# Ordering of the GpSimd stream: neighbour gathers, cutting of the next graph's features into bf16 parts, and the handover of those parts to the Vector engine

A Trainium2 kernel in raw Bass, reviewed for correctness before it was run.

## The reference

~~~python
import numpy as np
import jax
import jax.numpy as jnp
def _softmax(x, axis=-1):
    return jax.nn.softmax(x, axis=axis)
def _gelu(x):
    return jax.nn.gelu(x, approximate=True)
def _silu(x):
    return jax.nn.silu(x)
def _sigmoid(x):
    return jax.nn.sigmoid(x)
def _layernorm(x, axis=-1, eps=1e-5):
    m = jnp.mean(x, axis=axis, keepdims=True)
    v = jnp.var(x, axis=axis, keepdims=True)
    return (x - m) / jnp.sqrt(v + eps)
def _scatter_add(tgt, idx, src, axis=0):
    return tgt.at[idx].add(src)
def _segment_sum(src, seg, n):
    return jax.ops.segment_sum(src, seg, n)
kernel_name = 'mk_adj_resnorm_d1_adj_256_bc86ed'
def setup_inputs(seed: int = 0):
    np.random.seed(seed)
    _w = jnp.asarray
    def _rec_inputs():
        import jax
        import jax.numpy as jnp
        _gk = jax.random.key(seed)
        x = -0.0005146 + 1 * jax.random.normal(jax.random.fold_in(_gk, 1), (8, 2048, 256), jnp.float32)
        _a = jax.random.bernoulli(jax.random.fold_in(_gk, 2), 0.00390625, (8, 2048, 2048))
        _a = jnp.logical_or(_a, jnp.swapaxes(_a, -1, -2))
        _a = jnp.logical_or(_a, jnp.eye(2048, dtype=bool))
        adj = _a.astype(jnp.int32)
        return x, adj
    x, adj = _rec_inputs()
    def _L0_gnn_setup():
        import jax, jax.numpy as jnp
        import numpy as np
        B, N, C, OUT, S = (4, 2048, 256, 256, 25)
        DENSITY = 0.008
        key = jax.random.key(seed)
        kA, kX, kW = jax.random.split(key, 3)
        A = jax.random.bernoulli(kA, DENSITY, (B, N, N)).astype(jnp.int32)
        X = jax.random.normal(kX, (B, N, C), dtype=jnp.float32)
        W = jax.random.normal(kW, (2 * C, OUT), dtype=jnp.float32) * np.float32(1.0 / np.sqrt(2 * C))
        b = jnp.zeros((OUT,), dtype=jnp.float32)
        return {'A': A, 'X': X, 'W': W, 'b': b}
    _L0_gnn_all = _L0_gnn_setup()
    _L0_gnn_in = {k: v for k, v in _L0_gnn_all.items() if k in ('W', 'b', )}
    del _L0_gnn_all
    return {
        "x": x,
        "adj": adj,
        "L0_gnn_W": _L0_gnn_in["W"],
        "L0_gnn_b": _L0_gnn_in["b"],
    }
def reference(x, adj, L0_gnn_W, L0_gnn_b):
    import jax
    import jax.numpy as jnp
    def _L0_gnn_ref(A, X, W, b):
        import jax, jax.numpy as jnp
        import numpy as np
        B, N, C, OUT, S = (4, 2048, 256, 256, 25)
        DENSITY = 0.008
        mask = A != 0
        neg_inf = jnp.float32(-jnp.inf)
        pri = -jnp.arange(N, dtype=jnp.float32)
        scores = jnp.where(mask, pri, neg_inf)
        vals, idx = jax.lax.top_k(scores, S)
        valid = vals > neg_inf
        feats = jax.vmap(lambda x, i: x[i])(X, idx)
        feats = jnp.where(valid[..., None], feats, neg_inf)
        agg = feats.max(axis=2)
        degree = mask.sum(axis=-1)
        agg = jnp.where((degree <= S)[..., None], jnp.maximum(agg, 0.0), agg)
        h = jnp.concatenate([X, agg], axis=-1)
        out = jax.nn.relu(jnp.einsum('bnf,fo->bno', h, W) + b)
        return out
    x = _layernorm(x + _L0_gnn_ref(adj, x, L0_gnn_W, L0_gnn_b), axis=-1)
    return x
_drawn_inputs = setup_inputs
def setup_inputs(seed=0):
    import zlib
    import numpy as np
    out = dict(_drawn_inputs(seed))
    spreads = {'L0_gnn_b': (0.0, 0.1)}
    factors = {}
    for name, (base, spread) in spreads.items():
        noise = np.random.default_rng([zlib.crc32(name.encode()), seed]).standard_normal(out[name].shape)
        drawn = base * np.exp(spread * noise) if base else spread * noise
        out[name] = jnp.asarray(drawn.astype(out[name].dtype))
    for name, factor in factors.items():
        out[name] = (out[name] * factor).astype(out[name].dtype)
    return out
~~~

## The kernel before

This version deadlocked:

~~~text
DeadlockException: Deadlock detected!
simulate(): machine quiescent with 6 timeline(s) still parked — deadlock:
  core 0 I-10349: parked on SemWait { wait: SyncWait { sync_type: semaphore, id: 174, ant_name: Some("xp_ready"), wait_mode: sem_ge_reg, wait_value: None, wait_reg: Some("PE_tmp_10346") }, receive_overhead_ns: 12 }
  core 0 I-12084: parked on SemWait { wait: SyncWait { sync_type: semaphore, id: 173, ant_name: Some("parts_done"), wait_mode: sem_ge_reg, wait_value: None, wait_reg: Some("SP_tmp_151") }, receive_overhead_ns: 0 }
  core 0 I-12122: parked on SemWait { wait: SyncWait { sync_type: semaphore, id: 174, ant_name: Some("xp_ready"), wait_mode: sem_ge_reg, wait_value: None, wait_reg: Some("Pool_tmp_1216") }, receive_overhead_ns: 8 }
  core 0 I-4634: parked on SemWait { wait: SyncWait { sync_type: semaphore, id: 110, ant_name: Some("rows_in0"), wait_mode: sem_ge_reg, wait_value: None, wait_reg: Some("DVE_tmp_4631") }, receive_overhead_ns: 11 }
  core 0 I-6682: parked on SemWait { wait: SyncWait { sync_type: semaphore, id: 163, ant_name: Some("reduced"), wait_mode: sem_ge_reg, wait_value: None, wait_reg: Some("Activation_tmp_6679") }, receive_overhead_ns: 8 }
  core 0 I-6685: parked on DeviceAcquire { device: Engine { engine: Activation, component: WAIT_STAGE }, role: OTHER, parts: DeviceParts { mask: 65535, mode: 0 } }
  Core 0: PL waits for DVE, DVE waits for PL.
  The program has branches, so an instruction said to be still to come may never run.
[cut]
~~~

~~~python
from contextlib import ExitStack
import concourse.bass as bass
from concourse import mybir
from concourse.alu_op_type import AluOpType as ALU
P = 128
S = 25
MADE = 36
TOP = 32
U = 4
PEELED = 3
L = 2
GB = 1
G = 8
RG = -(-G // 8)
EPS = 1e-5
BIG = 3.0e38
CODE = 64
ECAP = 64
ACT = mybir.ActivationFunctionType
F32 = mybir.dt.float32
BF16 = mybir.dt.bfloat16
I32 = mybir.dt.int32
AX_X = mybir.AxisListType.X
AX_XY = mybir.AxisListType.XY
def build(nc: bass.Bass, x: bass.AP, adj: bass.AP, w: bass.AP, bias: bass.AP, out: bass.AP):
    B, N, C = x.shape
    OUT = w.shape[1]
    NT = B * N // P
    KB = N // P
    KC = C // P
    NQ = KB // 4
    W8 = P // 8
    NW = KB * W8
    NCH = L * KB // GB // 4
    TURNS = KB // U
    LAST = NT + 8
    x_rows = x.rearrange("b n c -> (b n) c")
    adj_rows = adj.rearrange("b n m -> (b n) m")
    out_rows = out.rearrange("b n c -> (b n) c")
    with ExitStack() as ctx:
        def sb(name, shape, dt=F32):
            return ctx.enter_context(nc.sbuf_tensor(name, shape, dt))
        def pb(name, shape, dt=F32):
            return ctx.enter_context(nc.psum_tensor(name, shape, dt))
        def sem(name):
            return ctx.enter_context(nc.semaphore(name))
        def sems(name, n):
            return [sem(f"{name}{k}") for k in range(n)]
        ident = sb("ident", [P, P])
        ident_h = sb("ident_h", [P, P], BF16)
        rank_all = sb("rank_all", [P, P], BF16)
        rank_kept = sb("rank_kept", [P, P], BF16)
        half = sb("half", [P, P], BF16)
        rank_bias = sb("rank_bias", [P, GB])
        left_of = sb("left_of", [P, KB, P], BF16)
        spread = sb("spread", [P, KB, P], BF16)
        in_all_row = sb("in_all_row", [P, 1], BF16)
        word_of = sb("word_of", [P, W8 + 1], BF16)
        key_base = sb("key_base", [P, KB, W8])
        bits = sb("bits", [P, 8], I32)
        idx_base = sb("idx_base", [P, NT])
        ones = sb("ones", [P, P])
        zeros = sb("zeros", [P, C])
        eps_sb = sb("eps_sb", [P, 1])
        kept_edge = sb("kept_edge", [P, 1])
        ecap_sb = sb("ecap_sb", [P, 1])
        w_sb = sb("w_sb", [P, 2 * KC, OUT])
        bias_sb = sb("bias_sb", [1, OUT])
        adj_sb = sb("adj_sb", [P, 2, N], I32)
        sign_sb = sb("sign_sb", [P, N], BF16)
        mask = sb("mask", [P, KB, P], BF16)
        left = sb("left", [P, P], BF16)
        kept = sb("kept", [P, KB, P], BF16)
        rank = sb("rank", [P, KB, P], BF16)
        pick = sb("pick", [P, 2, L, KB, P], BF16)
        rest = sb("rest", [P, KB, P], BF16)
        xp = sb("xp", [P, KB, 3, C], BF16)
        xp_next = sb("xp_next", [P, KB, 3, C], BF16)
        x_piece = sb("x_piece", [P, 2, C])
        left_over = sb("left_over", [P, C])
        x_sb = sb("x_sb", [P, U, C])
        key = sb("key", [P, KB, W8])
        words = sb("words", [P, 8 * RG])
        words_i = sb("words_i", [P, 8 * RG], I32)
        shifted = sb("shifted", [P, 8 * RG, 8], I32)
        word_place = sb("word_place", [P, 8 * RG], I32)
        cand = sb("cand", [P, 8 * RG, 8])
        found = sb("found", [P, 8 * RG])
        missing = sb("missing", [P, 8 * RG])
        idx = sb("idx", [P, 2, 8 * RG], I32)
        rows = sb("rows", [P, 2, G + NCH, C])
        crowded = sb("crowded", [P, 4])
        above = sb("above", [P, 4])
        row_max = sb("row_max", [P, C])
        least = sb("least", [P, 1])
        doubt = sb("doubt", [P, 2, U])
        again = sb("again", [1, 2], I32)
        agg = sb("agg", [P, U, C])
        score = sb("score", [P, N], I32)
        score_f = score[:].bitcast(F32)
        top = sb("top", [P, TOP])
        filled = sb("filled", [P, TOP])
        idx_all = sb("idx_all", [P, TOP], I32)
        floor = sb("floor", [P, 2])
        rows_all = sb("rows_all", [P, S, C])
        place = rows_all[:, 0:N // C, :].rearrange("p k c -> p (k c)")
        hT = sb("hT", [P, 2 * KC, P])
        z = sb("z", [P, 2, OUT])
        stats = sb("stats", [P, 6])
        mv = sb("mv", [P, 2, 2])
        std = sb("std", [P, 2])
        scale = sb("scale", [P, 2, 2])
        res = sb("res", [P, 2, OUT])
        ps_pick = [pb(f"ps_pick{k}", [P, 4, C]) for k in range(2)]
        ps_work = [pb(f"ps_work{k}", [P, 4 * P]) for k in range(3)]
        ORDER = ("mask0", "mask1", "hT", "row0", "row1", "row2", "row3", "group0", "group1", "group2", "group3", "y")
        bank = {name: ps_work[k % 3] for k, name in enumerate(ORDER)}
        ps_mask = [bank[f"mask{h}"][:].bitcast(BF16).rearrange("p (k r) -> p k r", k=8) for h in range(2)]
        ps_row = [bank[f"row{q}"][:].rearrange("p (k r) -> p k r", k=4) for q in range(NQ)]
        ps_group = [bank[f"group{q}"][:].rearrange("p (k r) -> p k r", k=4) for q in range(NQ)]
        ps_hT = bank["hT"][:].rearrange("p (k r) -> p k r", k=4)
        ps_y = bank["y"][:, 0:OUT]
        ps_misc = pb("ps_misc", [P, 512])
        n_words = KB * (W8 + 1)
        ps_words = ps_misc[:, 0:n_words].rearrange("p (k w) -> p k w", k=KB)
        ps_left = ps_misc[:, n_words:n_words + P]
        ps_count = ps_misc[:, n_words + P:n_words + P + 1]
        ps_again = ps_misc[0:1, n_words + P + 2:n_words + P + 2 + U]
        adj_in = sems("adj_in", 2)
        piece_in = sems("piece_in", 2)
        x_in = sems("x_in", U)
        w_in = sem("w_in")
        first_in = sem("first_in")
        rows_in = sems("rows_in", 2)
        out_done = sems("out_done", 2)
        constants = sem("constants")
        halves = sem("halves")
        sign_done = sem("sign_done")
        mask_t = sems("mask_t", 2)
        mask_done = sems("mask_done", 2)
        left_sum = sem("left_sum")
        left_done = sem("left_done")
        rank_sum = sems("rank_sum", NQ)
        kept_done = sems("kept_done", NQ)
        code_sum = sems("code_sum", NQ)
        rank_done = sems("rank_done", NQ)
        pick_done = sem("pick_done")
        words_sum = sem("words_sum")
        words_read = sem("words_read")
        chunk_done = sems("chunk_done", NCH)
        chunk_max = sems("chunk_max", NCH)
        zeroed = sem("zeroed")
        idx_ready = sem("idx_ready")
        gather_begun = sem("gather_begun")
        cut_begun = sem("cut_begun")
        redo_begun = sem("redo_begun")
        reduced = sem("reduced")
        doubt_ready = sem("doubt_ready")
        again_sum = sem("again_sum")
        again_ready = sem("again_ready")
        reviewed = sem("reviewed")
        all_adj_in = sem("all_adj_in")
        place_ready = sem("place_ready")
        all_idx_ready = sem("all_idx_ready")
        all_rows_in = sem("all_rows_in")
        all_reduced = sem("all_reduced")
        parts_done = sem("parts_done")
        xp_ready = sem("xp_ready")
        hT_sum = sem("hT_sum")
        hT_done = sem("hT_done")
        y_sum = sem("y_sum")
        residual_done = sem("residual_done")
        std_done = sem("std_done")
        scale_done = sem("scale_done")
        res_done = sem("res_done")
        dve_step = sem("dve_step")
        pool_step = sem("pool_step")
        block = ctx.enter_context(nc.Block())
        def steps(eng, step, last=LAST):
            for s in range(KB):
                step(s // U, s % U, None)
            with eng.Fori(1, B) as g:
                for u in range(U):
                    step(TURNS * g, u, g)
                with eng.Fori(1, TURNS) as k:
                    for u in range(U):
                        step(TURNS * g + k, u, None)
            for s in range(NT, last):
                step(s // U, s % U, None)
        def flat_steps(eng, step, last=LAST):
            for s in range(PEELED * U):
                step(s // U, s % U)
            with eng.Fori(PEELED, NT // U) as i:
                for u in range(U):
                    step(i, u)
            for s in range(NT, last):
                step(s // U, s % U)
        def lagged(i, u, lag):
            if isinstance(i, int):
                t = U * i + u - lag
                return divmod(t, U) if 0 <= t < NT else None
            return i + (u - lag) // U, (u - lag) % U
        def done(eng, sm, t, ago=0):
            if not isinstance(t, int) or t >= ago:
                eng.wait_ge(sm, t - ago + 1)
        def used(i, u):
            return U // 2 * i + u // 2
        @block.sync
        def _(sp):
            sp.dma_start(w_sb[:], w.rearrange("(k p) o -> p k o", p=P)).then_inc(w_in, 16)
            sp.dma_start(bias_sb[:], bias.rearrange("(a o) -> a o", a=1)).then_inc(w_in, 16)
            sp.dma_start(rows_all[:, 0:KB, :], x[0].rearrange("(k p) c -> p k c", p=P)).then_inc(first_in, 16)
            def load_adj(i, u):
                t, b = U * i + u, u % 2
                done(sp, sign_done, t, 2)
                sp.dma_start(adj_sb[:, b, :], adj_rows[bass.ds(t * P, P), :]).then_inc(adj_in[b], 16)
            def load_piece(i, u):
                t, b = U * i + u, u % 2
                done(sp, parts_done, t, 2)
                sp.dma_start(x_piece[:, b, :], x_rows[bass.ds((t + KB) * P, P), :]).then_inc(piece_in[b], 16)
            def load_x(i, u):
                t = U * i + u
                done(sp, residual_done, t, U)
                sp.dma_start(x_sb[:, u, :], x_rows[bass.ds(t * P, P), :]).then_inc(x_in[u], 16)
            def step(i, u, pieces=True):
                if lagged(i, u, 0):
                    load_adj(i, u)
                    if pieces:
                        load_piece(i, u)
                own = lagged(i, u, 6)
                if own:
                    load_x(*own)
            for s in range(PEELED * U):
                step(s // U, s % U)
            with sp.Fori(PEELED, NT // U - TURNS) as i:
                for u in range(U):
                    step(i, u)
            with sp.Fori(NT // U - TURNS, NT // U) as i:
                for u in range(U):
                    step(i, u, False)
            for s in range(NT, NT + 6):
                step(s // U, s % U, False)
        @block.gpsimd
        def _(pool):
            made = 0
            def then(ins):
                nonlocal made
                made += 1
                ins.then_inc(constants, 1)
                pool.wait_ge(constants, made)
            def select(ap, pattern, op, fill, base=0, cm=0):
                then(pool.affine_select(out=ap, in_=ap, pattern=pattern, compare_op=op, fill=fill, base=base,
                                        channel_multiplier=cm))
            for m in (ident, ident_h):
                then(pool.memset(m[:], 0.0))
                select(m[:], [[-1, P]], ALU.not_equal, 1.0, cm=1)
            for m, one, diag in ((rank_all, 1.0, 1.0 - 4 * CODE), (rank_kept, 0.5, 0.5 + CODE)):
                then(pool.memset(m[:], one))
                select(m[:], [[1, P]], ALU.is_ge, 0.0, cm=-1)
                select(m[:], [[-1, P]], ALU.not_equal, diag, cm=1)
            then(pool.memset(half[:], 0.5))
            then(pool.memset(left_of[:], 1.0))
            select(left_of[:], [[-1, KB], [1, P]], ALU.is_gt, 0.0)
            then(pool.memset(spread[:], -1.0))
            select(spread[:], [[-1, KB], [0, P]], ALU.is_equal, 0.0, cm=1)
            then(pool.memset(in_all_row[:], 1.0))
            select(in_all_row[:], [[0, 1]], ALU.is_equal, 0.0, base=-KB, cm=1)
            then(pool.memset(word_of[:, 0:W8], 0.0))
            then(pool.memset(word_of[:, W8:W8 + 1], 1.0))
            for k in range(8):
                select(word_of[:, 0:W8], [[-8, W8]], ALU.not_equal, float(2 ** k), base=-k, cm=1)
            for ap, pattern, base, cm in ((key_base[:], [[-256, NW]], 256 * NW, 0), (bits[:], [[1, 8]], 0, 0),
                                          (idx_base[:], [[N, B], [0, KB]], N, 0),
                                          (rank_bias[:], [[P, GB]], 1, 1)):
                then(pool.iota(ap, pattern=pattern, base=base, channel_multiplier=cm,
                               allow_small_or_imprecise_dtypes=True))
            for ap, value in ((ones[:], 1.0), (zeros[:], 0.0), (eps_sb[:], EPS), (ecap_sb[:], float(ECAP)),
                              (kept_edge[:], S - 4 * CODE - ECAP + 0.5)):
                then(pool.memset(ap, value))
            assert made == MADE, made
            def cut(i, u, k):
                t, b = U * i + u, u % 2
                n = 0
                def then(ins):
                    nonlocal n
                    n += 1
                    ins.then_inc(pool_step, 1)
                    pool.wait_ge(pool_step, n)
                pool.wait_ge(piece_in[b], 16 * (used(i, u) + 1))
                pool.sem_inc(cut_begun, 1)
                part = [xp_next[:, bass.ds(U * k + u, 1), q, :].rearrange("p a c -> p (a c)") for q in range(3)]
                then(pool.tensor_copy(part[0], x_piece[:, b, :]))
                then(pool.tensor_tensor(left_over[:], x_piece[:, b, :], part[0], ALU.subtract))
                then(pool.tensor_copy(part[1], left_over[:]))
                then(pool.tensor_tensor(left_over[:], left_over[:], part[1], ALU.subtract))
                then(pool.tensor_copy(part[2], left_over[:]))
                pool.sem_inc(parts_done, 1)
                pool.sem_clear(pool_step)
            def gather(i, u):
                t, b = U * i + u, u % 2
                done(pool, idx_ready, t)
                done(pool, zeroed, t)
                pool.sem_inc(gather_begun, 1)
                for k in range(G):
                    pool.indirect_dma_start(
                        out=rows[:, b, k, :], out_offset=None, in_=x_rows,
                        in_offset=bass.IndirectOffsetOnAxis(ap=idx[:, b, k:k + 1], axis=0),
                        bounds_check=B * N - 1, oob_is_err=False,
                    ).then_inc(rows_in[b], 16)
            def redo(i):
                pool.wait_ge(again_ready, i + 1)
                pool.sem_inc(redo_begun, 1)
                flag = pool.value_load(again[0:1, 0:1], min_val=0, max_val=U * P)
                with pool.If(flag > 0):
                    for u in range(U):
                        t = U * i + u
                        if u > 0:
                            pool.wait_ge(all_reduced, t)
                            pool.sem_inc(redo_begun, 1)
                        pool.iota(place, pattern=[[-1, N]], base=N, channel_multiplier=0,
                                  allow_small_or_imprecise_dtypes=True).then_inc(place_ready, 1)
                        pool.dma_start(score[:], adj_rows[bass.ds(t * P, P), :]).then_inc(all_adj_in, 16)
                        pool.wait_ge(all_idx_ready, t + 1)
                        pool.sem_inc(redo_begun, 1)
                        for k in range(S):
                            pool.indirect_dma_start(
                                out=rows_all[:, k, :], out_offset=None, in_=x_rows,
                                in_offset=bass.IndirectOffsetOnAxis(ap=idx_all[:, k:k + 1], axis=0),
                            ).then_inc(all_rows_in, 16)
                with pool.Else():
                    pool.inc_swdge_sem([all_adj_in], [16 * U])
                    pool.inc_swdge_sem([all_rows_in], [16 * S * U])
                pool.wait_ge(reviewed, i + 1)
            def step(i, u, k=None):
                if u == U - 1 and lagged(i, 0, U):
                    redo(i - 1)
                two = lagged(i, u, 2)
                if two:
                    gather(*two)
                if k is not None:
                    cut(i, u, k)
            for u in range(U):
                step(0, u, 0)
            with pool.Fori(1, TURNS) as k:
                for u in range(U):
                    step(k, u, k)
            with pool.Fori(1, B - 1) as g:
                with pool.Fori(0, TURNS) as k:
                    for u in range(U):
                        if u == 0:
                            pool.wait_ge(xp_ready, g + 1)
                        step(TURNS * g + k, u, k)
            with pool.Fori(NT // U - TURNS, NT // U) as i:
                for u in range(U):
                    step(i, u)
            for s in range(NT, LAST):
                step(s // U, s % U)
        @block.vector
        def _(dve):
            dve.wait_ge(constants, MADE)
            dve.tensor_scalar(rank_bias[:], rank_bias[:], 0.5, None, ALU.mult).then_inc(halves, 1)
            n = 0
            def then(ins):
                nonlocal n
                n += 1
                ins.then_inc(dve_step, 1)
                dve.wait_ge(dve_step, n)
            def fresh():
                nonlocal n
                dve.sem_clear(dve_step)
                n = 0
            first = rows_all[:, 0:KB, :]
            dve.wait_ge(first_in, 16)
            then(dve.tensor_copy(xp[:, :, 0, :], first))
            then(dve.tensor_tensor(first, first, xp[:, :, 0, :], ALU.subtract))
            then(dve.tensor_copy(xp[:, :, 1, :], first))
            then(dve.tensor_tensor(first, first, xp[:, :, 1, :], ALU.subtract))
            then(dve.tensor_copy(xp[:, :, 2, :], first))
            dve.sem_inc(xp_ready, 1)
            fresh()
            def new_parts(g):
                dve.wait_ge(parts_done, KB * g)
                dve.wait_ge(chunk_done[NCH - 1], KB * g)
                then(dve.tensor_copy(xp[:], xp_next[:]))
                dve.sem_inc(xp_ready, 1)
                fresh()
            def selects(i, u):
                t, b = U * i + u, u % 2
                done(dve, rank_done[NQ - 1], t)
                for q in range(L):
                    dve.tensor_scalar(pick[:, b, q, :, :], rank[:], float(CODE + 1 + q), None,
                                      ALU.is_equal).then_inc(dve_step, 1)
                dve.tensor_scalar(rest[:], rank[:], float(CODE + 1 + L), None, ALU.is_ge).then_inc(dve_step, 1)
                nonlocal n
                n += L + 1
                dve.wait_ge(dve_step, n)
                dve.sem_inc(pick_done, 1)
                fresh()
            def extract(i, u):
                t, b = U * i + u, u % 2
                done(dve, words_sum, t)
                then(dve.scalar_tensor_tensor(out=key[:], in0=ps_words[:, :, 0:W8], scalar=0.0, in1=key_base[:],
                                              op0=ALU.is_gt, op1=ALU.mult))
                then(dve.tensor_tensor(key[:], ps_words[:, :, 0:W8], key[:], ALU.add))
                then(dve.tensor_reduce(crowded[:, u:u + 1], ps_words[:, :, W8], AX_X, ALU.add))
                then(dve.tensor_scalar(above[:, u:u + 1], ps_count, float(ECAP - S) - 0.5, None, ALU.is_lt))
                dve.sem_inc(words_read, 1)
                for r in range(RG):
                    eight = words[:, 8 * r:8 * r + 8]
                    then(dve.max(out=eight, in_=key[:]))
                    if r < RG - 1:
                        then(dve.match_replace(out=key[:], in_to_replace=eight, in_values=key[:], imm_value=0.0))
                then(dve.tensor_copy(words_i[:], words[:]))
                shape = (P, 8 * RG, 8)
                then(dve.tensor_tensor(shifted[:], words_i[:].unsqueeze(2).broadcast_to(shape),
                                       bits[:].unsqueeze(1).broadcast_to(shape), ALU.logical_shift_right))
                then(dve.tensor_scalar(shifted[:], shifted[:], 1, None, ALU.bitwise_and))
                then(dve.tensor_scalar(word_place[:], words_i[:], 8, 3, ALU.logical_shift_right,
                                       ALU.logical_shift_left))
                then(dve.tensor_tensor(cand[:], word_place[:].unsqueeze(2).broadcast_to(shape),
                                       bits[:].unsqueeze(1).broadcast_to(shape), ALU.subtract))
                then(dve.tensor_tensor(cand[:], cand[:], shifted[:], ALU.mult))
                for r in range(RG):
                    eight = found[:, 8 * r:8 * r + 8]
                    then(dve.max(out=eight, in_=cand[:]))
                    if r < RG - 1:
                        then(dve.match_replace(out=cand[:], in_to_replace=eight, in_values=cand[:], imm_value=0.0))
                then(dve.tensor_scalar(missing[:], found[:], 0.0, -1.0e6, ALU.is_equal, ALU.mult))
                then(dve.scalar_tensor_tensor(out=found[:], in0=found[:], scalar=idx_base[:, bass.ds(t, 1)],
                                              in1=missing[:], op0=ALU.subtract, op1=ALU.add))
                then(dve.tensor_scalar(idx[:, b, :], found[:], -1.0, None, ALU.mult))
                dve.sem_inc(idx_ready, 1)
                fresh()
            def chunk(i, u, c):
                t, b = U * i + u, u % 2
                done(dve, chunk_done[c], t)
                dve.tensor_reduce(rows[:, b, G + c, :], ps_pick[c % 2][:].rearrange("p o c -> p c o"), AX_X,
                                  ALU.max).then_inc(chunk_max[c], 1)
            def reduce(i, u):
                t, b = U * i + u, u % 2
                dve.wait_ge(rows_in[b], 16 * G * (used(i, u) + 1))
                done(dve, chunk_max[NCH - 1], t)
                done(dve, hT_sum, t, U)
                then(dve.tensor_reduce(row_max[:], rows[:, b, :, :].rearrange("p k c -> p c k"), AX_X, ALU.max))
                dve.sem_inc(reduced, 1)
                then(dve.tensor_scalar(agg[:, u, :], row_max[:], 0.0, None, ALU.max, ALU.min, accum_out=least[:]))
                then(dve.tensor_scalar(crowded[:, u:u + 1], crowded[:, u:u + 1], G + 0.5, None, ALU.is_gt))
                then(dve.scalar_tensor_tensor(out=least[:], in0=least[:], scalar=0.0, in1=above[:, u:u + 1],
                                              op0=ALU.is_le, op1=ALU.mult))
                then(dve.tensor_tensor(doubt[:, 0, u:u + 1], least[:], crowded[:, u:u + 1], ALU.max))
                if u == U - 1:
                    dve.sem_inc(doubt_ready, 1)
                fresh()
            def redo(i, u):
                t = U * i + u
                dve.wait_ge(all_adj_in, 16 * (t + 1))
                dve.wait_ge(place_ready, t + 1)
                then(dve.scalar_tensor_tensor(out=score_f, in0=score[:], scalar=0.0, in1=place,
                                              op0=ALU.not_equal, op1=ALU.mult))
                for r in range(TOP // 8):
                    eight = top[:, 8 * r:8 * r + 8]
                    then(dve.max(out=eight, in_=score_f))
                    if r < TOP // 8 - 1:
                        then(dve.match_replace(out=score_f, in_to_replace=eight, in_values=score_f, imm_value=0.0))
                then(dve.scalar_tensor_tensor(out=filled[:], in0=top[:], scalar=0.0,
                                              in1=top[:, 0:1].broadcast_to((P, TOP)),
                                              op0=ALU.is_equal, op1=ALU.mult))
                then(dve.tensor_tensor(filled[:], filled[:], top[:], ALU.add))
                then(dve.tensor_scalar(filled[:], filled[:], 1.0, -1.0, ALU.max, ALU.mult))
                then(dve.tensor_scalar(floor[:, 0:1], top[:, S:S + 1], 0.0, -BIG, ALU.is_gt, ALU.mult))
                then(dve.tensor_scalar(floor[:, 1:2], top[:, 0:1], 0.0, BIG, ALU.is_gt, ALU.mult))
                then(dve.tensor_scalar(idx_all[:], filled[:], idx_base[:, bass.ds(t, 1)], None, ALU.add))
                dve.sem_inc(all_idx_ready, 1)
                dve.wait_ge(all_rows_in, 16 * S * (t + 1))
                then(dve.tensor_reduce(row_max[:], rows_all[:].rearrange("p k c -> p c k"), AX_X, ALU.max))
                dve.sem_inc(all_reduced, 1)
                then(dve.tensor_scalar(agg[:, u, :], row_max[:], floor[:, 0:1], floor[:, 1:2], ALU.max, ALU.min))
                fresh()
            def review(i):
                dve.wait_ge(again_sum, i + 1)
                then(dve.tensor_reduce(again[:, 0:1], ps_again, AX_X, ALU.max))
                dve.sem_inc(again_ready, 1)
                flag = dve.value_load(again[0:1, 0:1], min_val=0, max_val=U * P)
                fresh()
                with dve.If(flag > 0):
                    for u in range(U):
                        redo(i, u)
                with dve.Else():
                    dve.sem_inc(place_ready, U)
                    dve.sem_inc(all_idx_ready, U)
                    dve.sem_inc(all_reduced, U)
                dve.sem_inc(reviewed, 1)
            def residual(i, u):
                t, b = U * i + u, u % 2
                done(dve, y_sum, t)
                done(dve, res_done, t, 2)
                then(dve.scalar_tensor_tensor(out=z[:, b, :], in0=ps_y, scalar=0.0,
                                              in1=x_sb[:, u, :], op0=ALU.max, op1=ALU.add))
                then(dve.bn_stats(out=stats[:], in_=z[:, b, :]))
                then(dve.bn_aggr(out=mv[:, b, :], in_=stats[:]))
                dve.sem_inc(residual_done, 1)
                fresh()
            def scales(i, u):
                t, b = U * i + u, u % 2
                done(dve, std_done, t)
                then(dve.reciprocal(scale[:, b, 0:1], std[:, b:b + 1]))
                then(dve.scalar_tensor_tensor(out=scale[:, b, 1:2], in0=mv[:, b, 0:1], scalar=-1.0,
                                              in1=scale[:, b, 0:1], op0=ALU.mult, op1=ALU.mult))
                dve.sem_inc(scale_done, 1)
                fresh()
            def step(i, u, graph):
                one, two, three, eight = (lagged(i, u, k) for k in (1, 2, 3, 8))
                if graph is not None and u == 2:
                    new_parts(graph)
                if eight:
                    residual(*eight)
                if u == U - 1 and lagged(i, 0, U):
                    review(i - 1)
                if two:
                    extract(*two)
                    for c in range(NCH - 2):
                        chunk(*two, c)
                if one:
                    selects(*one)
                if two:
                    for c in range(NCH - 2, NCH):
                        chunk(*two, c)
                if three:
                    reduce(*three)
                if eight:
                    scales(*eight)
            steps(dve, step)
        @block.scalar
        def _(act):
            act.wait_ge(halves, 1)
            def signs(i, u):
                t, b = U * i + u, u % 2
                act.wait_ge(adj_in[b], 16 * (used(i, u) + 1))
                done(act, mask_t[1], t, 1)
                act.activation(sign_sb[:], adj_sb[:, b, :], ACT.Sign).then_inc(sign_done, 1)
            def masks(i, u):
                t = U * i + u
                if not isinstance(t, int) or t > 0:
                    act.wait_ge(rank_sum[NQ - 1], t)
                for h in range(2):
                    done(act, mask_t[h], t)
                    act.activation(mask[:, 8 * h:8 * h + 8, :], ps_mask[h], ACT.Square).then_inc(mask_done[h], 1)
            def lefts(i, u):
                t = U * i + u
                done(act, left_sum, t)
                act.activation(left[:], ps_left, ACT.Relu, scale=-1.0,
                               bias=ecap_sb[:, 0:1]).then_inc(left_done, 1)
            def keeps(i, u):
                t = U * i + u
                for q in range(NQ):
                    done(act, rank_sum[q], t)
                    if q == 0:
                        done(act, code_sum[NQ - 1], t, 1)
                    act.activation(kept[:, 4 * q:4 * q + 4, :], ps_row[q], ACT.Sign, scale=-1.0,
                                   bias=kept_edge[:, 0:1]).then_inc(kept_done[q], 1)
            def ranks(i, u):
                t = U * i + u
                for q in range(NQ):
                    done(act, code_sum[q], t)
                    if q == 0:
                        done(act, pick_done, t, 1)
                    for k in range(GB):
                        last = act.activation(rank[:, 4 * q + k:4 * q + 4:GB, :], ps_group[q][:, k::GB, :],
                                              ACT.Identity, bias=rank_bias[:, k:k + 1])
                        if k == GB - 1:
                            last.then_inc(rank_done[q], 1)
            def zero_rows(i, u):
                t, b = U * i + u, u % 2
                done(act, reduced, t, 2)
                act.activation(rows[:, b, 0:G, :], zeros[:].unsqueeze(1).broadcast_to((P, G, C)),
                               ACT.Copy).then_inc(zeroed, 1)
            def columns(i, u):
                t = U * i + u
                done(act, hT_sum, t)
                done(act, y_sum, t, 1)
                act.copy(hT[:], ps_hT).then_inc(hT_done, 1)
            def deviation(i, u):
                t, b = U * i + u, u % 2
                done(act, residual_done, t)
                act.activation(std[:, b:b + 1], mv[:, b, 1:2], ACT.Sqrt, bias=eps_sb[:, 0:1]).then_inc(std_done, 1)
            def normalise(i, u):
                t, b = U * i + u, u % 2
                done(act, scale_done, t)
                if not isinstance(i, int) or U * i + u >= 2:
                    act.wait_ge(out_done[b], 16 * used(i, u))
                act.activation(res[:, b, :], z[:, b, :], ACT.Identity, bias=scale[:, b, 1:2],
                               scale=scale[:, b, 0:1]).then_inc(res_done, 1)
                done(act, res_done, t)
                act.dma_start(out_rows[bass.ds(t * P, P), :], res[:, b, :]).then_inc(out_done[b], 16)
            def step(i, u):
                now, one, two, seven, eight, nine = (lagged(i, u, k) for k in (0, 1, 2, 7, 8, 9))
                if two:
                    zero_rows(*two)
                if one:
                    masks(*one)
                if eight:
                    deviation(*eight)
                if now:
                    signs(*now)
                if one:
                    lefts(*one)
                if seven:
                    columns(*seven)
                if one:
                    keeps(*one)
                    ranks(*one)
                if nine:
                    normalise(*nine)
            flat_steps(act, step, LAST + 1)
            for o in out_done:
                act.wait_ge(o, 16 * NT // 2)
        @block.tensor
        def _(pe):
            pe.wait_ge(constants, MADE)
            pe.wait_ge(w_in, 32)
            pe.wait_ge(xp_ready, 1)
            def flip(i, u):
                t = U * i + u
                done(pe, sign_done, t)
                for h in range(2):
                    done(pe, rank_done[2 + h], t, 1)
                    for k in range(8):
                        c = 8 * h + k
                        last = pe.transpose(ps_mask[h][:, k, :], sign_sb[:, c * P:(c + 1) * P], ident_h[:])
                    last.then_inc(mask_t[h], 1)
            def count_left(i, u):
                t = U * i + u
                done(pe, words_read, t, 1)
                for c in range(KB):
                    if c % 8 == 0:
                        done(pe, mask_done[c // 8], t)
                    last = pe.matmul(ps_left, left_of[:, c, :], mask[:, c, :], start=(c == 0), stop=(c == KB - 1))
                last.then_inc(left_sum, 1)
            def rank_in_row(i, u, q):
                t = U * i + u
                if q == 0:
                    done(pe, left_done, t)
                elif q == 2:
                    if not isinstance(t, int) or t >= 6:
                        pe.wait_ge(hT_done, t - 5)
                    else:
                        done(pe, rank_done[1], t, 1)
                elif q == 3:
                    done(pe, kept_done[0], t)
                pe.matmul(ps_row[q], rank_all[:], mask[:, 4 * q:4 * q + 4, :], start=True, stop=False)
                for k in range(4):
                    last = pe.matmul(ps_row[q][:, k, :], spread[:, 4 * q + k, :], left[:], start=False, stop=(k == 3))
                last.then_inc(rank_sum[q], 1)
            def rank_in_group(i, u, q):
                t = U * i + u
                done(pe, kept_done[q], t)
                if q < 3:
                    done(pe, kept_done[q + 1], t)
                else:
                    done(pe, rank_done[0], t)
                last = pe.matmul(ps_group[q], rank_kept[:], kept[:, 4 * q:4 * q + 4, :], start=True, stop=(GB == 1))
                for k in range(1, GB):
                    for j in range(k):
                        for m in range(0, 4, GB):
                            last = pe.matmul(ps_group[q][:, m + k, :], half[:], kept[:, 4 * q + m + j, :],
                                             start=False, stop=True)
                last.then_inc(code_sum[q], 1)
            def word_sums(i, u):
                t = U * i + u
                done(pe, pick_done, t)
                done(pe, left_done, t)
                for c in range(KB):
                    pe.matmul(ps_words[:, c, :], rest[:, c, :], word_of[:], start=True, stop=True)
                pe.matmul(ps_count, left[:], in_all_row[:], start=True, stop=True).then_inc(words_sum, 1)
            def picks(i, u, c):
                t, b = U * i + u, u % 2
                if c < 2:
                    done(pe, chunk_max[NCH - 2 + c], t, 1)
                else:
                    done(pe, chunk_max[c - 2], t)
                for o in range(4):
                    q, grp = divmod(4 * c + o, KB // GB)
                    for k in range(GB):
                        for part in range(3):
                            last = pe.matmul(ps_pick[c % 2][:, o, :], pick[:, b, q, GB * grp + k, :],
                                             xp[:, GB * grp + k, part, :], start=(k == 0 and part == 0),
                                             stop=(k == GB - 1 and part == 2))
                last.then_inc(chunk_done[c], 1)
            def doubts(i):
                pe.wait_ge(doubt_ready, i + 1)
                pe.matmul(ps_again, ones[:, 0:1], doubt[:, 0, :], start=True, stop=True).then_inc(again_sum, 1)
            def turn_h(i, u):
                t = U * i + u
                pe.wait_ge(x_in[u], 16 * (i + 1))
                if u == 0:
                    pe.wait_ge(reviewed, i + 1)
                done(pe, residual_done, t, 1)
                if isinstance(t, int) and t == 0:
                    pe.wait_ge(rank_done[1], 6)
                for c in range(KC):
                    pe.transpose(ps_hT[:, c, :], x_sb[:, u, c * P:(c + 1) * P], ident[:])
                for c in range(KC):
                    last = pe.transpose(ps_hT[:, KC + c, :], agg[:, u, c * P:(c + 1) * P], ident[:])
                last.then_inc(hT_sum, 1)
            def output(i, u):
                t = U * i + u
                done(pe, hT_done, t)
                if not isinstance(t, int) or t + 6 < NT:
                    pe.wait_ge(rank_done[1], t + 7)
                pe.matmul(ps_y, ones[0:1, :], bias_sb[:], start=True, stop=False)
                for c in range(2 * KC):
                    last = pe.matmul(ps_y, hT[:, c, :], w_sb[:, c, :], start=False, stop=(c == 2 * KC - 1))
                last.then_inc(y_sum, 1)
            def step(i, u, graph):
                one, two, seven = (lagged(i, u, k) for k in (1, 2, 7))
                if two:
                    if u == U - 1 and lagged(i, 0, U):
                        pe.wait_ge(again_ready, i)
                    word_sums(*two)
                if one:
                    flip(*one)
                if graph is not None and u == 2:
                    pe.wait_ge(xp_ready, graph + 1)
                for c in range(NCH):
                    eighth = 8 * c // NCH
                    if one and eighth == (0 if NCH < 8 else 1):
                        count_left(*one)
                    if seven and eighth == 2:
                        turn_h(*seven)
                    if one and eighth == (2 if NCH < 8 else 3):
                        rank_in_row(*one, 0)
                        rank_in_row(*one, 1)
                    if one and eighth == 4:
                        rank_in_row(*one, 2)
                        rank_in_row(*one, 3)
                        if NCH < 8:
                            rank_in_group(*one, 0)
                            rank_in_group(*one, 1)
                    if one and eighth == 5:
                        rank_in_group(*one, 0)
                        rank_in_group(*one, 1)
                    if one and eighth == 6:
                        rank_in_group(*one, 2)
                        rank_in_group(*one, 3)
                    if two:
                        picks(*two, c)
                if seven:
                    output(*seven)
                if u == 2 and lagged(i, 0, U):
                    doubts(i - 1)
            steps(pe, step)
_INS = ["x", "adj", "L0_gnn_W", "L0_gnn_b"]
def kernel(**inputs):
    import numpy as _np
    import concourse.bacc as _bacc
    from concourse import mybir as _mybir
    from concourse.bass_utils import run_bass_kernel_spmd as _run
    nc = _bacc.Bacc("TRN2", target_bir_lowering=False, num_devices=1)
    arrays, args = {}, []
    for name in _INS:
        a = _np.ascontiguousarray(inputs[name])
        arrays[f"in_{name}_dram"] = a
        args.append(nc.dram_tensor(f"in_{name}_dram", a.shape, _mybir.dt.from_np(a.dtype), kind="ExternalInput").ap())
    shape = tuple(inputs["x"].shape)
    args.append(nc.dram_tensor("out_0_dram", shape, _mybir.dt.float32, kind="ExternalOutput").ap())
    build(nc, *args)
    r = _run(nc, [arrays], core_ids=[0])
    return r.results[0]["out_0_dram"]
~~~

## The change

GpSimd cuts the features of graph g+1 into three bf16 parts in `xp_next` while graph g is processed, and the Vector engine copies them into `xp` at each graph boundary. The change places the wait that protects `xp_next` inside `step`, directly before `cut`. The neighbour gathers and the review of earlier tiles are then issued ahead of it. All cutting loops share this path and pass the graph number `g`, which is 0 by default for the first graph.

~~~diff
--- before.py
+++ after.py
@@ -330,15 +330,17 @@
                 with pool.Else():
                     pool.inc_swdge_sem([all_adj_in], [16 * U])
                     pool.inc_swdge_sem([all_rows_in], [16 * S * U])
                 pool.wait_ge(reviewed, i + 1)
-            def step(i, u, k=None):
+            def step(i, u, k=None, g=0):
                 if u == U - 1 and lagged(i, 0, U):
                     redo(i - 1)
                 two = lagged(i, u, 2)
                 if two:
                     gather(*two)
                 if k is not None:
+                    if u == 0:
+                        pool.wait_ge(xp_ready, g + 1)
                     cut(i, u, k)
             for u in range(U):
                 step(0, u, 0)
             with pool.Fori(1, TURNS) as k:
@@ -346,11 +348,9 @@
                     step(k, u, k)
             with pool.Fori(1, B - 1) as g:
                 with pool.Fori(0, TURNS) as k:
                     for u in range(U):
-                        if u == 0:
-                            pool.wait_ge(xp_ready, g + 1)
-                        step(TURNS * g + k, u, k)
+                        step(TURNS * g + k, u, k, g)
             with pool.Fori(NT // U - TURNS, NT // U) as i:
                 for u in range(U):
                     step(i, u)
             for s in range(NT, LAST):
~~~

## The check

The check is the build for the chip, then a run in the instruction-level simulator with its race detector on. The run must end, and the outputs must be finite and agree with the reference within bounds. The ways it can end:

A. it passes
B. a data race: two accesses to the same memory (SBUF, PSUM or DRAM) that nothing orders, a PSUM bank conflict among them
C. a semaphore race: a wait that different increments can meet, or an increment or clear that is not ordered with a wait and can change what the wait sees
D. deadlock or hang: instructions wait on each other for ever, whether the build finds the cycle, the simulator stops, or the run times out
E. NaN or inf turns up in an output or on the way
F. wrong values: finite, but they differ from the reference by more than the check allows
G. a read of memory that was never written or still holds another tile's data, or an access out of bounds
H. the build refuses the kernel: no space, an operand or instruction that the hardware rules do not allow, or a check of the builder such as low-precision accumulation
I. the chip stops the program with an error

## The review, before the run

**The old cycle.** With KB = 16, GpSimd reached step 16 and waited for `xp_ready >= 2` before `gather(14)`. The Vector engine raises `xp_ready` to 2 in `new_parts(1)`, at step 18. Its step 17 runs `reduce(14)`, which waits on `rows_in[0]` from that gather. The report agrees: DVE is parked on `rows_in0` and Pool on `xp_ready`.

**After the change.** Step 16 issues `gather(14)` and then waits.
- `gather(14)` needs `idx_ready` from `extract(14)` (DVE step 16) and `zeroed` from ACT step 16.
- DVE step 16 runs `reduce(13)`, whose gather belongs to Pool step 15. Step 17 runs `reduce(14)`, now issued.
- `new_parts(1)` wants `parts_done >= 16`, given by cuts 0 to 15. It also wants `chunk_done[7] >= 16`, which `chunk(15, 7)` already awaited in step 17.
- `gather(15)` at Pool step 17 is needed only by `reduce(15)`, late in DVE step 18, after `new_parts`.

**Other engines while Pool waits.**
- SP stops at `load_piece(18)`, which needs `parts_done >= 17`. `load_adj(17)`, `load_adj(18)`, `load_x(10)` and `load_x(11)` come before that stop. DVE up to step 18 needs nothing later.
- PE waits for `xp_ready >= 2` in step 18, before `picks(16)` and after all of `picks(15)`.
- ACT `zero_rows(16)` needs `reduced(14)`, from DVE step 17.
- `review` and `redo` fall at u = 3, steps 15 and 19, outside the window.
- The pattern repeats every 16 steps for g = 1..6. The last graph does not cut.

**First graph.** The default `g=0` gives `xp_ready >= 1`. DVE raises it after its initial cut, which needs only `constants` and `first_in`. There is no cycle.

**`xp_next`.** Pool writes it; `new_parts` reads it after `dve.wait_ge(parts_done, KB * g)`. The next overwrite follows `pool.wait_ge(xp_ready, g + 1)`, and the copy is awaited before that increment. Cuts with u > 0 or k > 0 follow in program order. Slot `U * k + u` covers 0..15 in each graph. Cuts total 112 = 16·7, matching `load_piece` for t = 0..111.

**`xp`.** It is overwritten only after `chunk_done[7] >= 16g`. PE then waits for `graph + 1`.

**`x_piece`, `left_over`, `pool_step`.** A load waits until the cut two tiles back is done. `piece_in[b]` has one DMA in flight. The clear of `pool_step` follows a same-engine wait for every increment.

**`rows`, `idx`.** `zeroed(t)` follows `reduced(t-2)`, and the gather follows `zeroed`. `idx[b]` is rewritten after `reduce(t-2)` saw all 8 DMAs (16·8 per tile).

**PSUM.** `ps_pick` takes four banks, `ps_work` three and `ps_misc` one, so all eight are used. Reuse of the three work banks is covered by `mask_done`, `rank_done`, `kept_done`, `hT_done` and `residual_done`. In `ps_misc`, `words_read`, `left_done` and `again_ready` keep reads and PE writes apart. No accumulation group is interrupted by another `start=True` in its bank.

**Redo handshake.** Both branches add U to the place, index and reduced counts, 16·U to `all_adj_in` and 16·S·U to `all_rows_in`. Both engines branch on the same `again`. It is rewritten only after later gathers, which Pool issues after reading it.

**Numerics.** −255, 64.5 and ranks up to 89 are exact in bf16. `kept_edge` = −294.5 separates rank 25 from 26. The largest word key, about 65,791, is exact in fp32. Missing neighbours get an index past `bounds_check` and leave the zeroed row. Degree above 25 with a non-positive maximum, or more than 8 leftovers, goes to the exact redo.

**Tail.** `review(31)`, `redo(31)` and `doubts(31)` each run once, at steps NT+3, NT+3 and NT+2.

**Least trust.** The graph boundary itself, `new_parts` with the Pool wait: the old run never got past it, so everything after step 18 is untested. A rarely taken redo branch comes second.

Chances: A 0.78, B 0.05, C 0.04, D 0.05, E 0.01, F 0.04, G 0.01, H 0.01, I 0.01.

Forecast: A

## The result

The version passed the check.

## Why

**What the earlier run decides.** In the old GpSimd loop the wait on `xp_ready` stood before the call of `step`. With KB = 16, the first trip of `g = 1` is step 16. There the wait for `xp_ready >= 2` preceded `gather(14)`, which `lagged(i, u, 2)` places in that same step.

On the Vector engine, step 17 runs `reduce(14)`, the tile three back. Step 18 (u = 2) opens with `new_parts(1)`, which raises `xp_ready` to 2. So Pool waited for an increment that stood in the Vector stream after a wait for Pool's own gather.

The printed report fits this. DVE is parked on `rows_in0`, the semaphore of even tiles, and Pool on `xp_ready`. PE on `xp_ready`, SP on `parts_done` and Activation on `reduced` are downstream of that pair.

**Why the new order closes it.** `step` now calls `gather(*two)` first. `pool.wait_ge(xp_ready, g + 1)` follows, directly before `cut(i, u, k)`. Before DVE reaches `new_parts(1)` it needs gathers only up to tile 14, and these are now issued. `reduce(15)` comes later in step 18, after `new_parts`, and `gather(15)` is in Pool step 17. The margin is therefore the place of one call. If `new_parts` stood after `reduce(*three)`, the same kind of cycle would return with tile 15 (not run).

**Counts.** `dve.wait_ge(parts_done, KB * g)` asks for 16g. When Pool stands at step 16g it has finished exactly cuts 0 to 16g − 1. `new_parts(g)` raises `xp_ready` to g + 1, the number Pool waits for. A wait for g + 2 would need `new_parts(g + 1)`, which needs cuts that Pool had not made, and would hang (not run).

**`xp_next`.** GpSimd writes it and the Vector engine copies it. The copy is inside `then`, so its completion is awaited before `dve.sem_inc(xp_ready, 1)`. Pool's next overwrite is behind the wait for that increment. The argument in `step(TURNS * g + k, u, k, g)` matters here. With the default `g=0` left in place, the wait would be for 1, met long before. Cut 16 could then overwrite slot 0 during the copy: an unordered access (not run).

**The first graph.** The default asks for `xp_ready >= 1`, which the Vector engine gives after its opening cut. That cut needs only `constants` and `first_in`, so the added wait cannot close a cycle.

**`xp` and `x_piece`.** The copy into `xp` waits for `chunk_done[NCH - 1]` at 16g, after PE's last read for the old graph. PE waits for `graph + 1` before it reads again. `done(sp, parts_done, t, 2)` keeps one load per half of `x_piece` in flight.

**Not settled.** The pass shows that the run ended, the race detector stayed quiet and the values agreed. It does not show whether the branch under `with pool.If(flag > 0):` was ever taken. No run without the `xp_ready` wait is shown, so the need for it rests on the code.

## On a chip

The Trainium skill's page "Debugging Trainium Hangs" gives too many descriptors for the SBUF carveout of the Pool queue as a cause of hangs; the exact redo issues 25 indirect gathers per tile there, and nothing shown tells whether that path ran or how close it comes on a chip. The SBUF page says that a Vector instruction in a 2-port mode locks GpSimd out of the shared ports, which may move the timing of Pool's work beside Vector instructions such as those in `selects`; during the copies into `xp` for g = 1 to 6 Pool stands at its wait, and no chip run is shown.

## The review in hindsight

The forecast was right. The step that decided it was laying the two streams beside each other with real step numbers: "Step 17 runs `reduce(14)`, now issued", and then that `gather(15)` "is needed only by `reduce(15)`, late in DVE step 18, after `new_parts`". The first shows that the old cycle is gone, and the second that the move did not leave one a tile later.

The review also followed SP, PE and Activation while Pool waits. For SP it counted what had already been issued, such as `load_adj(18)` before the stop at `load_piece(18)`. A stalled producer there could have formed a longer cycle. It checked that `xp_ready >= 1` for the first graph is met without Pool's cutting.

It named the graph boundary as the place of least trust, which is where the earlier run had stopped, and gave its reason for the doubt. No real flaw stands out. It did not spell out that the passed `g` is what keeps the wait strong in later graphs, though its check of `xp_next` quotes the condition `g + 1`.

## What to carry to other kernels

When one engine's stream does two kinds of work, place a wait that protects one of them directly before that work. An earlier place also holds back the other work, which the signalling engine may need before it can signal; that is how the earlier version stopped.
After such a move, write out by step number what each engine must finish before the awaited increment, and check the tile after the one that was stuck as well.
Check too that the wait still stands before every overwrite, with the right count on every loop that shares the code.
